# A change to a kernel

A Trainium2 kernel in raw Bass. Each change is traced through the code before it is run; then its result is given, and at the end why.

## The inputs

From the reference program:

~~~python
kernel_name = 'mk_perceiver_d1_seqx_r8_78c792'
~~~

The reference program's inputs, by name, type and shape:

~~~text
x: float32 [16, 64, 512]
ctx_4096: float32 [16, 128, 512]
L0_xattn_Wq: float32 [4096, 512]
L0_xattn_Wk: float32 [1024, 512]
L0_xattn_Wv: float32 [1024, 512]
L0_xattn_Wd: float32 [512, 4096]
L0_attn_Wq: float32 [512, 512]
L0_attn_bq: float32 [512]
L0_attn_Wk: float32 [512, 512]
L0_attn_bk: float32 [512]
L0_attn_Wv: float32 [512, 512]
L0_attn_bv: float32 [512]
L0_attn_Wo: float32 [512, 512]
L0_attn_bo: float32 [512]
L0_ffn_W_base: float32 [512, 512]
L0_ffn_b_base: float32 [512]
L0_ffn_W_gate: float32 [8, 512]
L0_ffn_W_thr: float32 [1, 512]
L0_ffn_b_thr: float32 [1]
L0_ffn_A: float32 [8, 16, 512]
L0_ffn_B: float32 [8, 512, 16]
~~~

## The kernel

This version passes the check below. Parts that the changes do not touch are left out, as marked.

~~~python
from contextlib import ExitStack
import concourse.bass as bass
from concourse import mybir
F32 = mybir.dt.float32
F32R = mybir.dt.float32r
ALU = mybir.AluOpType
ACT = mybir.ActivationFunctionType
AXX = mybir.AxisListType.X
P = 128
B, S, D = 16, 64, 512
KT = D // P
TOK = B * S
NT = TOK // P
# ... lines 14 to 16 left out
NKV = 8
REP = 4
SH = 32
SD = D // SH
# ... lines 21 to 25 left out
S_SCALE = float(SD) ** -0.5
# ... lines 27 to 29 left out
SCH = 4
NSU = 2 * KT
UNITS = [(0, 0), (1, 0), (0, 1), (1, 1), (2, 0), (3, 0), (2, 1), (3, 1)]
WARM_UP = 16
C_ID, C_COS, C_SIN, C_MASK, C_PAR = 0, 128, 192, 256, 320
# ... lines 35 to 47 left out
def build(nc, x, ctxT, w_k, w_v, w_q, w_d, w_s, w_o, w_b, w_ag, w_eb, consts, bias_cols, bias_rows, b_thr,
          kscr, vscr, out):
    es = ExitStack()
    with es:
# ... lines 52 to 79 left out
        qr = sb(xs, "qr", [P, B, REP, S])
        kr = sb(xs, "kr", [P, B, S])
# ... lines 82 to 123 left out
        kb[0] = sb(ss, "kb0", [P, HB, 2, S])
        qm[0] = sb(ss, "qm0", [P, HB, 2, S])
        vts = sb(ss, "vts", [P, HALF])
        vc[0] = sb(ss, "vc0", [P, HB, 2, 64])
        kb[1] = sb(ss, "kb1", [P, HB, 2, S])
        qm[1] = sb(ss, "qm1", [P, HB, 2, S])
# ... lines 130 to 137 left out
        osel = [sb(ss, f"osel{i}", [P, 2 * S]) for i in range(2)]
# ... lines 139 to 164 left out
        pj, sc, tp, pv = pb("pj"), pb("sc"), pb("tp"), pb("pv")
# ... lines 166 to 183 left out
        x_done = sem("x_done")
# ... lines 185 to 189 left out
        scored, masked, maxed, subbed = sem("scored"), sem("masked"), sem("maxed"), sem("subbed")
# ... lines 191 to 194 left out
        ln_hi, ln2_lo, ln3_lo = sem("ln_hi"), sem("ln2_lo"), sem("ln3_lo")
        proj, pj_act = sem("proj"), sem("pj_act")
        zeroed, bq_done = sem("zeroed"), sem("bq_done")
        vt_t, vc_done = sem("vt_t"), sem("vc_done")
# ... lines 199 to 206 left out
        def rep(ap, n):
            return ap.unsqueeze(1).to_broadcast([ap.shape[0], n, S])
        def per_group(ap, n):
            return ap.unsqueeze(2).to_broadcast([P, n, S])
        mask3 = rep(cst[:, C_MASK:C_MASK + S], 8)
        mask4 = cst[:, C_MASK:C_MASK + S].unsqueeze(1).unsqueeze(1).to_broadcast([P, 2, 4, S])
        pv4 = pv[:, :, :].rearrange("p a (n q) -> p a n q", q=S)
        def by_bank(t, c):
            return t[:, c, :, :].rearrange("p n (a q) -> p a n q", q=S)
        N_SM = 4 * NKV
        N_SS = SCH * NSU
        XD0 = 7
        N_PAIR = 2 * NKV
        k_bank = [pj[:, 0, :], pj[:, 1, :], tp[:, 0, :], tp[:, 1, :]]
        A_BANK, B_BANK, C_BANK, T_BANK = pj[:, 0, :], pj[:, 1, :], tp[:, 1, :], tp[:, 0, :]
        O_BANK = [B_BANK, sc[:, 0, :], sc[:, 1, :], B_BANK, sc[:, 0, :], sc[:, 1, :], B_BANK, C_BANK]
        O6_BANK = [B_BANK, sc[:, 0, :], sc[:, 1, :], B_BANK, sc[:, 0, :], A_BANK, B_BANK, C_BANK]
# ... lines 224 to 226 left out
        x7src = [xblock(0, 0), xblock(1, 0), xblock(1, 1), xblock(0, 0), xblock(1, 1), xblock(0, 1), xblock(1, 0)]
        def x7b(i, hl):
            return x7[:, i, hl, :].rearrange("p (k t) -> p k t", k=2)
        def q_out(p, k):
            r, h = RES[k]
            return qr[:, h * HB:(h + 1) * HB, 2 * p + r, :]
        def bs(ap):
            return ap.rearrange("p (b s) -> p b s", s=S)
        late = []
        for t in range(KT):
            late.append((w_s[t, :, 0:1024], ws[t][:, 0, :, 0:256], ws[t][:, 1, :, 0:256], 256))
            late.append((w_s[t, :, 1024:1536], ws[t][:, 0, :, 256:384], ws[t][:, 1, :, 256:384], 128))
        for i in range(2):
            late.append((w_o[:, i * 1024:(i + 1) * 1024], woh[:, 2 * i:2 * i + 2, :], wol[:, 2 * i:2 * i + 2, :], D))
        N_SELF = len(late)
        for i in range(2):
            late.append((w_b[:, i * 1024:(i + 1) * 1024], wbh[:, 2 * i:2 * i + 2, :], wbl[:, 2 * i:2 * i + 2, :], D))
        late.append((w_eb, weh[:, :].unsqueeze(1), wel[:, :].unsqueeze(1), D))
        LATE_AT = {4: 1, 5: 4, 6: 8, 7: 10, 8: 16, 9: 20}
        BIAS_AT = (6, 7, 11, 12, 14, 15, 18, 19)
        OUT_AT = N_SS - 6
        OUT_SHARE = 6
        def late_raw(i):
            width = late[i][3]
            n = late[i][1].shape[1]
            return raw2[i % 2][:, 0:n * width].rearrange("p (k c) -> p k c", k=n)
# ... lines 253 to 259 stand in the diff
            if n < NT:
                return cq[n % 2][:, :]
            return ((t1[1], sw[1], t1[0], sw[0]), sm4)[n // NT - 1][n % 4][:, :]
        def fin_bank(i):
            return (pj, pv, tp)[i // 2 % 3][:, i % 2, :]
        def ri(m, k):
            return Q0 + 4 * m + k
        FIRST = [(0, 0), (1, 0), (0, 2), (1, 2), (0, 1), (1, 1), (0, 3), (1, 3)]
        FIRST_DVE = (5, 7)
        block = es.enter_context(nc.Block())
        @block.sync
        def _(sp):
            def load_x(i):
                sp.dma_start(X[:, 2 * i:2 * i + 2, :], x[:, 2 * i:2 * i + 2, :]).then_inc(s_x[i], 16)
            def load_ctx(half, i):
                c = slice(half * HALF, (half + 1) * HALF)
                sp.dma_start(cT[:, 2 * i:2 * i + 2, c], ctxT[:, 2 * i:2 * i + 2, c]).then_inc(s_ctx[2 * half + i], 16)
            def load_piece(j):
                sp.dma_start(raw2[j % 2], piece_src[j]).then_inc(s_w[j % 2], 16)
            def spill_k(ki):
                g, h = K_TILES[ki]
                sp.wait_ge(rope, ki + 1)
                sp.dma_start(kscr[g, :, h * HALF:(h + 1) * HALF], kst[ki % 2][:, :]).then_inc(s_ks[ki % 2], 16)
            def spill_v(vi):
                sp.wait_ge(vcp, vi + 1)
                g = 4 * (vi // NT)
                sp.dma_start(vscr[g:g + 4, :, vi % NT, :].rearrange("g p d -> p g d"),
# ... lines 287 to 339 left out
            sp.wait_ge(x_done, XD0)
            load_q(1, 0, raw8b)
            def head(g, last):
# ... lines 343 to 345 left out
                sp.wait_ge(scored, 4 * g + 4)
# ... lines 347 to 357 left out
            with sp.Fori(0, NKV - 2) as g:
# ... lines 359 to 367 left out
            head(NKV - 2, True)
            late_load(2)
            late_load(3)
            sp.wait_ge(wd_lo, 2 * NKV)
# ... lines 372 to 374 left out
            sp.wait_ge(proj, ST * NSU)
# ... lines 376 to 384 left out
        def _(pool):
# ... lines 386 to 395 left out
            def rope_sin(par, n):
                pool.wait_ge(swp, n + 1)
                pool.tensor_tensor(bs(sw[par][:, :]), bs(sw[par][:, :]), rep(cst[:, C_SIN:C_SIN + S], HB),
                                   ALU.mult).then_inc(sin_done, 1)
            def rope_add(par, n, o):
                pool.wait_ge(t1_done, n + 1)
                pool.wait_ge(sin_done, n + 1)
                pool.tensor_tensor(o, bs(t1[par][:, :]), bs(sw[par][:, :]), ALU.add).then_inc(rope, 1)
# ... lines 404 to 414 left out
            def subtract_max(n, c):
                pool.wait_ge(maxed, n + 1)
                s3 = bs(sm4[c][:, :])
                pool.tensor_tensor(s3, s3, per_group(mx[:, c, :], 8), ALU.subtract).then_inc(subbed, 1)
            def normalise(n, c):
                pool.wait_ge(recd, n + 1)
                s3 = bs(sm4[c][:, :])
                pool.tensor_tensor(s3, s3, per_group(rz[:, c, :], 8), ALU.mult).then_inc(normed, 1)
# ... lines 423 to 437 left out
            def head(g, n, more, first=False):
                for c in range(2):
                    subtract_max(4 * g + c, c)
                for c in range(2):
                    normalise(4 * g + c, c)
                for c in range(2, 4):
                    subtract_max(4 * g + c, c)
                for p in range(2):
# ... lines 446 to 450 left out
                    if p == 0:
                        for c in range(2, 4):
                            normalise(4 * g + c, c)
# ... lines 454 to 456 left out
            with pool.Fori(1, NKV - 2) as g:
                head(g, g + 1, True)
            head(NKV - 2, NKV - 1, False)
# ... lines 460 to 463 left out
                t, h = UNITS[v]
                pool.wait_ge(o_hi, v + 1)
                pool.tensor_tensor(al[:, t, h * HALF:(h + 1) * HALF], ot[v % 2][:, :],
                                   ah[:, t, h * HALF:(h + 1) * HALF].bitcast(F32),
                                   ALU.subtract).then_inc(o_lo, 1)
            q = 4 * (NKV - 1)
            subtract_max(q, 0)
            subtract_max(q + 1, 1)
            normalise(q, 0)
            normalise(q + 1, 1)
            subtract_max(q + 2, 2)
            subtract_max(q + 3, 3)
            normalise(q + 2, 2)
            normalise(q + 3, 3)
            late_lo(0)
            late_lo(1)
            late_lo(2)
            pool.wait_ge(stp, 7 * N_PAIR)
            pool.memset(kb[0][:, :, :, :], 0.0).then_inc(zeroed, 1)
            late_lo(3)
            ln_pow(2)
            pool.wait_ge(outx, 8 * NKV)
            for t in (kb[1], vc[0], vc[1]):
                pool.memset(t[:, :, :, :], 0.0).then_inc(zeroed, 1)
            ln_pow(3)
            subtract_max(N_SM, 0)
# ... lines 490 to 501 stand in the diff
                if n in BIAS_AT:
                    i = BIAS_AT.index(n)
                    if i == 0:
                        pool.wait_ge(s_row, 16)
                        pool.wait_ge(ln_xn, 2 * NT)
                    pool.tensor_tensor(X[:, i, :], X[:, i, :], brow_o[:, :], ALU.add).then_inc(xbo, 1)
                if v and c == (1 if v == NSU - 2 else 2):
                    split_out(v - 1)
            split_out(NSU - 1)
            ln_pow(4)
            for i in range(N_SELF, len(late)):
                late_lo(i)
            ln_pow(5)
            pool.wait_ge(s_row2, 32)
            for i in range(NT):
                pool.wait_ge(ln_xn, 2 * NT + i + 1)
                pool.tensor_tensor(X[:, i, :], X[:, i, :], brow_b[:, :], ALU.add).then_inc(xbo, 1)
        @block.scalar
        def _(act):
            def hi(src, dst, s):
                act.activation(dst, src, ACT.Copy).then_inc(s, 1)
            def piece_hi(j):
                act.wait_ge(s_w[j % 2], 16 * (j // 2 + 1))
                hi(raw2[j % 2].rearrange("p (k c) -> p k c", k=pieces[j].shape[2]), pieces[j][:, 0], phi)
            def ctx_hi(half, ks):
                c = slice(half * HALF, (half + 1) * HALF)
# ... lines 528 to 531 left out
            def swap(par, src):
                act.activation(sw[par][0:64, :], src[64:128, :], ACT.Copy)
                act.activation(sw[par][64:128, :], src[0:64, :], ACT.Copy).then_inc(swp, 1)
# ... lines 535 to 543 left out
            def v_copy(vi):
# ... lines 545 to 547 left out
                act.activation(vst[vi % 2][:, :], pv[:, vi % 2, :], ACT.Copy).then_inc(vcp, 1)
# ... lines 549 to 601 left out
            def swap_q(par, n, k, src, ready):
# ... lines 603 to 607 left out
                swap(par, src)
# ... lines 609 to 623 left out
            def exp(n, c, scale):
                act.wait_ge(subbed, n + 1)
                act.activation(sm4[c][:, :], sm4[c][:, :], ACT.Exp, scale=scale).then_inc(exped, 1)
# ... lines 627 to 635 left out
            def head(g, n, more, first=False):
# ... lines 637 to 640 left out
                exp(q, 0, X_SCALE)
                part_copy(pc, 14 * n + 1, A_BANK)
                exp(q + 1, 1, X_SCALE)
# ... lines 644 to 648 left out
                exp(q + 2, 2, X_SCALE)
                p_copy(q, 0)
                part_copy(pc, 14 * n + 4, C_BANK)
                exp(q + 3, 3, X_SCALE)
# ... lines 653 to 680 left out
            with act.Fori(1, NKV - 2) as g:
                head(g, g + 1, True)
            head(NKV - 2, NKV - 1, False)
# ... lines 684 to 701 left out
            def q_tile(v):
# ... lines 703 to 705 left out
                for par in range(2):
                    last = act.activation(qm[v % 2][:, :, par, :], src, ACT.Identity,
                                          bias=bqm[:, par, t:t + 1], scale=cst[:, C_PAR + par:C_PAR + par + 1])
# ... lines 709 to 712 left out
            def pt_copy(n):
                act.wait_ge(pt_t, n + 1)
                act.activation(pts[n % 2][:, :], tp[:, n % 2, :], ACT.Copy).then_inc(pt_done, 1)
            def out_hi(v):
                t, h = UNITS[v]
                act.wait_ge(ssel, SCH * v + SCH)
                hi(ot[v % 2][:, :], ah[:, t, h * HALF:(h + 1) * HALF], o_hi)
            q, g = 4 * (NKV - 1), NKV - 1
            exp(q, 0, X_SCALE)
            exp(q + 1, 1, X_SCALE)
            p_copy(q, 0)
            exp(q + 2, 2, X_SCALE)
            exp(q + 3, 3, X_SCALE)
# ... lines 726 to 728 left out
            late_hi(1)
            act.wait_ge(s_cols, 32)
            for par in range(2):
                act.activation(bqm[:, par, :], bcol[:, 0, :], ACT.Copy,
                               scale=cst[:, C_PAR + par:C_PAR + par + 1]).then_inc(bq_done, 1)
            c_hi(q + 1, 1)
            p_copy(q + 2, 2)
            late_hi(2)
            p_copy(q + 3, 3)
            late_hi(3)
            c_hi(q + 2, 2)
            c_hi(q + 3, 3)
            for n in range(NT, NT + 4):
                ln_hi_tile(n)
            act.wait_ge(bq_done, 2)
            act.wait_ge(zeroed, 1)
            k_tile(0)
            q_tile(0)
            v_tile(0)
            exp(N_SM, 0, S_SCALE)
            act.wait_ge(zeroed, 2)
            k_tile(1)
            exp(N_SM + 1, 1, S_SCALE)
            q_tile(1)
            for n in range(NT + 4, 2 * NT):
                ln_hi_tile(n)
# ... lines 755 to 763 stand in the diff
                if c == 1 and v:
                    out_hi(v - 1)
                if c == 1 and 0 < v < NSU - 1:
                    v_tile(v + 1)
                elif c >= 2 and v + 2 < NSU:
                    (k_tile if c == 2 else q_tile)(v + 2)
                if n >= N_SS - 2:
                    late_hi(N_SELF + n - N_SS + 2)
            out_hi(NSU - 1)
            for n in range(2 * NT, 3 * NT):
                ln_hi_tile(n, xf)
                if n == 2 * NT + 3:
                    late_hi(len(late) - 1)
            act.wait_ge(gate, 3)
            act.activation(ge[:, :, :], ge[:, :, :], ACT.Exp)
            act.activation(gt[:, :], gt[:, :], ACT.Exp, scale=-1.0).then_inc(gexp, 1)
            for i in range(2):
                act.wait_ge(hw_t, i + 1)
                hi(sc[:, i, :], hth[:, i * 512:(i + 1) * 512], hw_hi)
        @block.vector
        def _(dve):
            seq = [0]
            def link(ins):
                seq[0] += 1
                ins.then_inc(dve_seq, 1)
                dve.wait_ge(dve_seq, seq[0])
# ... lines 790 to 810 left out
            def ln_apply(n):
# ... lines 812 to 817 left out
                elif n == NT:
                    dve.wait_ge(rope, Q0 + 8 * NKV)
                elif n >= NT + 4:
                    dve.wait_ge(ln_t, n - 3)
                if n == 2 * NT:
                    dve.wait_ge(pt_t, N_SS)
                dve.tensor_scalar(ln_tmp(n), X[:, i, :], mv[:, i, 0:1], rstd[:, i:i + 1],
                                  ALU.subtract, ALU.mult).then_inc(ln_xn, 1)
            def ln_lo(n):
                i = n % NT
                dve.wait_ge(ln_hi, n - NT + 1)
                dve.tensor_tensor(xl[:, :, i * P:(i + 1) * P], ln_bank(n).rearrange("p (k t) -> p k t", k=KT),
                                  xh[:, :, i * P:(i + 1) * P].bitcast(F32),
                                  ALU.subtract).then_inc(ln2_lo if n < 2 * NT else ln3_lo, 1)
            def ln_half(first):
                ln_apply(first)
                for n in range(first + 1, first + 4):
                    ln_apply(n)
                    ln_lo(n - 1)
                ln_lo(first + 3)
# ... lines 838 to 847 left out
            def t1_mul(par, n, src):
                dve.wait_ge(rope, n - 1)
                dve.tensor_tensor(bs(t1[par][:, :]), bs(src), rep(cst[:, C_COS:C_COS + S], HB),
                                  ALU.mult).then_inc(t1_done, 1)
            def t1_k(ki):
# ... lines 853 to 855 left out
                dve.tensor_tensor(bs(t1[ki % 2][:, :]), bs(k_bank[ki % 4]), rep(cst[:, C_COS:C_COS + S], HB),
                                  ALU.mult).then_inc(t1_done, 1)
            def block_lo(i):
                dve.wait_ge(x7hi, i + 1)
                dve.tensor_tensor(x7b(i, 1), x7src[i], x7b(i, 0).bitcast(F32), ALU.subtract).then_inc(x_done, 1)
# ... lines 861 to 880 left out
            def c_add(par, products, copies, was, bank, copy):
# ... lines 882 to 884 left out
                dve.tensor_tensor(cq[par][:, :], bank, copy[:, :], ALU.add).then_inc(cadd, 1)
# ... lines 886 to 922 left out
            A2, C2 = B_BANK, pv[:, 0, :]
# ... lines 924 to 928 left out
            w7_sum(3, raw8b)
            for p, a in enumerate((A_BANK, A2)):
                dve.wait_ge(stp, 9 + p)
                t1_mul(p, Q0 + 2 + p, a)
            for p, (c, copy) in enumerate(((C_BANK, pc), (C2, pcb))):
                c_add(p, 11 + p, 5 + p, Q0 + 1 + p, c, copy)
                dve.wait_ge(cadd, 3 + p)
                t1_mul(p, Q0 + 4 + p, cq[p][:, :])
            c_add(0, 13, 3, Q0 + 5, C_BANK, u2)
            dve.wait_ge(t1_done, Q0 + 6)
            c_add(1, 14, 4, Q0 + 6, C2, u2b)
            dve.wait_ge(cadd, 5)
            t1_mul(0, Q0 + 6, cq[0][:, :])
            w7_lo(2, 0, 0)
            rope_add(5)
            dve.wait_ge(cadd, 6)
            t1_mul(1, Q0 + 7, cq[1][:, :])
            w7_lo(2, 0, 1)
            rope_add(7)
            for i in range(2):
                dve.wait_ge(s_vs[i], 16 * NVT // 2)
            def mask_max(n, c):
                s3 = bs(sm4[c][:, :])
                dve.wait_ge(scored, n + 1)
                dve.tensor_tensor(s3, bs(sc[:, c % 2, :]), mask3, ALU.add).then_inc(masked, 1)
                dve.wait_ge(masked, n + 1)
# ... lines 955 to 963 stand in the diff
            def sum_rec(n, c):
                dve.wait_ge(exped, n + 1)
                dve.tensor_reduce(zs[:, c, :], bs(sm4[c][:, :]), AXX, ALU.add).then_inc(summed, 1)
                dve.wait_ge(summed, n + 1)
                dve.reciprocal(rz[:, c, :], zs[:, c, :]).then_inc(recd, 1)
            def c_lo(q, c):
                dve.wait_ge(pv_hi, q + 1)
                dve.tensor_tensor(by_bank(cl, c % 2), pv4, by_bank(ch, c % 2).bitcast(F32),
                                  ALU.subtract).then_inc(pv_lo, 1)
            def wd_split(g, i, h, lo):
                dve.wait_ge(wd_hi, 2 * g + i + 1)
                c = slice(2 * i, 2 * i + 2)
                dve.tensor_tensor(lo[:, c].rearrange("p k c -> p (k c)"), rawd[i][:, :],
                                  h[:, c].rearrange("p k c -> p (k c)").bitcast(F32), ALU.subtract).then_inc(wd_lo, 1)
            def out_add(g, j, banks=O_BANK):
                dve.wait_ge(outx, 8 * g + j + 1)
                dve.tensor_tensor(X[:, j, :], X[:, j, :], banks[j], ALU.add).then_inc(x_done, 1)
            def head(g, n, more, first=False):
                q = 4 * g
                def c_mix(p, k):
                    m = 2 * n + p
                    if k == 0:
                        c_add(p, 7 * m + 2, 3 * m + 1, Q0 + 7 if first and p == 0 else ri(m - 1, 1) + 1, C_BANK, pc)
                    elif k == 1:
                        c_add((p + 1) % 2, 7 * m + 5, 3 * m + 3, ri(m - 1, 3) + 1, A_BANK, pc)
                    else:
# ... lines 990 to 1001 left out
                sum_rec(q, 0)
                c_mix(0, 0)
                sum_rec(q + 1, 1)
# ... lines 1005 to 1019 left out
                sum_rec(q + 2, 2)
                sum_rec(q + 3, 3)
# ... lines 1022 to 1045 left out
            with dve.Fori(1, NKV - 2) as g:
                head(g, g + 1, True)
            head(NKV - 2, NKV - 1, False)
            def out_stats(i):
                dve.wait_ge(x_done, XD0 + 8 * (NKV - 1) + i + 1)
                ln_stats(i)
            q, g = 4 * (NKV - 1), NKV - 1
# ... lines 1053 to 1056 left out
            sum_rec(q, 0)
            sum_rec(q + 1, 1)
# ... lines 1059 to 1061 left out
            sum_rec(q + 2, 2)
            out_add(g - 1, 6)
            sum_rec(q + 3, 3)
# ... lines 1065 to 1084 left out
            for n in range(NT, NT + 4):
                ln_lo(n)
# ... lines 1087 to 1093 left out
            mask_max_s(0)
            ln_apply(NT + 4)
            mask_max_s(1)
            ln_apply(NT + 5)
            sum_rec(N_SM, 0)
            ln_apply(NT + 6)
            sum_rec(N_SM + 1, 1)
            ln_apply(NT + 7)
            def vc_copy(v):
                h = v % 2
                dve.wait_ge(vt_t, v + 1)
                src = tp[:, 0, :].rearrange("p (b t j d) -> p b t j d", b=4, t=2, j=2)
                dst = vc[h][:, :, :, :].rearrange("p (b o) t c -> p b o t c", o=2)
                for j in range(2):
                    for odd in range(2):
                        last = dve.tensor_copy(dst[64 * j:64 * j + 64, :, odd, :, 32 * j:32 * j + 32],
                                               src[64 * odd:64 * odd + 64, :, :, j, :])
                last.then_inc(vc_done, 1)
            def select_out(n):
                v, c = n // SCH, n % SCH
                t, h = UNITS[v]
                src = pv[:, n % 2, 0:256].rearrange("p (b r q) -> p b r q", b=2, r=2)
                dve.wait_ge(spv, n + 1)
                if n >= 2:
                    dve.wait_ge(ssel, n - 1)
                o3 = osel[n % 2][:, :].rearrange("p (b q) -> p b q", q=S)
                dve.tensor_scalar(o3, src[:, :, 0, :], cst[:, C_PAR:C_PAR + 1], bcol[:, 2, t:t + 1],
                                  ALU.mult, ALU.add).then_inc(ssel1, 1)
                dve.wait_ge(ssel1, n + 1)
                if c == 0 and v >= 2:
                    dve.wait_ge(o_lo, v - 1)
                dve.scalar_tensor_tensor(ot[v % 2][:, c * P:(c + 1) * P].rearrange("p (b q) -> p b q", q=S),
                                         src[:, :, 1, :], cst[:, C_PAR + 1:C_PAR + 2], o3,
                                         ALU.mult, ALU.add).then_inc(ssel, 1)
            def out_add_s(i):
                dve.wait_ge(outp, i + 1)
                dve.wait_ge(xbo, i + 1)
                dve.tensor_tensor(X[:, i, :], X[:, i, :], pj[:, i % 2, :], ALU.add).then_inc(sadd, 1)
                dve.wait_ge(sadd, i + 1)
                ln_stats(i)
# ... lines 1134 to 1157 stand in the diff
            for n in range(2 * NT, 2 * NT + 4):
                ln_apply(n)
            out_add_s(4)
            out_add_s(5)
            for n in range(2 * NT, 2 * NT + 4):
                ln_lo(n)
            out_add_s(6)
            out_add_s(7)
            ln_eps(1)
            def hg_copy(i):
                dve.wait_ge(hg_t, i + 1)
                dve.tensor_copy(hg[:, 2 * i:2 * i + 2, :],
                                sc[:, i % 2, 0:2 * (P + NG)].rearrange("p (a c) -> p a c", a=2)).then_inc(hg_c, 1)
            hg_copy(0)
            hg_copy(1)
            ln_half(2 * NT + 4)
            hg_copy(2)
            hg_copy(3)
            dve.wait_ge(hg_c, 4)
            logits = hg[:, :, P:P + NE]
            def per_e(ap):
                return ap.unsqueeze(2).to_broadcast([P, NT, NE])
            dve.tensor_reduce(gm[:, :], logits, AXX, ALU.max).then_inc(gate, 1)
            dve.wait_ge(gate, 1)
            dve.tensor_tensor(ge[:, :, :], logits, per_e(gm[:, :]), ALU.subtract).then_inc(gate, 1)
            dve.wait_ge(s_cols, 32)
            dve.tensor_scalar(gt[:, :], hg[:, :, P + NE], bthr[:, 0:1], None, ALU.add).then_inc(gate, 1)
# ... lines 1185 to 1204 left out
            for i in range(2):
                dve.wait_ge(hw_hi, i + 1)
                dve.tensor_tensor(htl[:, i * 512:(i + 1) * 512], sc[:, i, :],
# ... lines 1208 to 1213 left out
        def _(pe):
# ... lines 1215 to 1248 left out
            def v_tile(vi):
# ... lines 1250 to 1254 left out
                for k in range(KT):
                    for part, (a, r) in enumerate(((cxh, 0), (cxh, 1), (cxl, 0))):
                        last = pe.matmul(pv[:, vi % 2, :], a[:, k, tok], wv[gg][:, r, k, :],
# ... lines 1258 to 1272 left out
            for _ in range(WARM_UP):
                pe.matmul(pv[:, 0, :], x7[:, 0, 0, 0:P], x7[:, 0, 0, P:640], start=True, stop=True)
# ... lines 1275 to 1282 left out
            A2, C2 = B_BANK, pv[:, 0, :]
            pe.wait_ge(t1_done, NKT)
            pe.wait_ge(swp, NKT)
            for p, (a, c) in enumerate(((A_BANK, C_BANK), (A2, C2))):
                pe.wait_ge(wlo, 2 + 2 * p)
                pe.wait_ge(x_done, 2)
# ... lines 1289 to 1292 left out
            for p, a in enumerate((A_BANK, A2)):
                pe.wait_ge(x_done, 5)
                pe.wait_ge(pcp, 1 + p)
                product(a, p, W_S2, X_T2, False, False).then_inc(stp, 1)
            for p, a in enumerate((A_BANK, A2)):
                pe.wait_ge(x_done, 6)
                pe.wait_ge(pcp, 3 + p)
                product(a, p, W_S3, X_T3, False, False).then_inc(stp, 1)
            for p, a in enumerate((A_BANK, A2)):
                pe.wait_ge(x_done, 7)
# ... lines 1303 to 1310 left out
            def scores_x(g, j, held=False):
                h, c = j // 2, j % 2
                if h == 1:
                    pe.wait_ge(masked, 4 * g + j - 1)
                else:
                    pe.wait_ge(x_done, XD0 + 8 * g - 3 + (0 if held else c))
                for b in range(4):
                    bb = 8 * h + 4 * c + b
                    for hp in range(2):
                        blk = (b // 2 * 2 + hp) * 2 + b % 2
                        for r in range(2):
                            last = pe.matmul(sc[64 * r:64 * r + 64, c, blk * S:(blk + 1) * S],
                                             qr[:, bb, 2 * hp + r, :], kr[:, bb, :], start=True, stop=True)
                last.then_inc(scored, 1)
# ... lines 1325 to 1329 left out
            def pv_x(g, j):
# ... lines 1331 to 1336 left out
                for bp in range(2):
                    for bo in range(2):
                        rows, cols = slice(64 * bo, 64 * bo + 64), slice(bp * 256, (bp + 1) * 256)
                        last = pe.matmul(pv[:, bo, cols], vv[rows, 4 * h + 2 * c + bp, :], pt[c][rows, cols],
                                         start=True, stop=True)
                last.then_inc(pv_t, 1)
            def out_x(g, j, banks=O_BANK, wh=wdh, wl=wdl):
# ... lines 1344 to 1346 left out
                c, at = i // 2, i % 2 * REP
                for r in range(REP):
                    if j == 0 and r % 2 == 0:
                        pe.wait_ge(wd_lo, 2 * g + r // 2 + 1)
                    for part, (a, w) in enumerate(((ch, wh), (cl, wh), (ch, wl))):
                        last = pe.matmul(banks[j], a[:, c, at + r, :], w[:, r, :],
                                         start=(r == 0 and part == 0), stop=(r == REP - 1 and part == 2))
                last.then_inc(outx, 1)
            def head(g, n, more, first=False):
# ... lines 1356 to 1358 left out
                def added(j):
                    pe.wait_ge(x_done, XD0 + 8 * g + j + 1)
# ... lines 1361 to 1393 left out
                pe.wait_ge(masked, 4 * g + 3)
# ... lines 1395 to 1397 left out
                pe.wait_ge(masked, 4 * g + 4)
# ... lines 1399 to 1423 left out
            with pe.Fori(1, NKV - 2) as g:
                head(g, g + 1, True)
            head(NKV - 2, NKV - 1, False)
            def proj_s(v, tile, first=0, end=3 * KT):
# ... lines 1428 to 1433 left out
                for m in range(first, end):
                    i, part = m // 3, m % 3
                    if k == 0:
                        i, part = (m // 2, m % 2 * 2) if m < 2 * KT else (m - 2 * KT, 1)
                        if m == 2 * KT:
                            pe.wait_ge(ln2_lo, 4)
# ... lines 1440 to 1443 left out
            def proj_s_free(k, t, h, tile):
                if k == 0:
                    pe.wait_ge(ln_hi, 4)
                    pe.wait_ge(x_done, XD0 + 8 * NKV - 3)
                elif k == 1:
                    pe.wait_ge(x_done, XD0 + 8 * NKV - 1)
                elif k == 2 * ST:
                    pe.wait_ge(ln2_lo, NT)
                if k >= 2:
                    pe.wait_ge(pj_act, k - 1)
                if h == 0:
                    pe.wait_ge(llo, 2 * t + (2 if tile == 1 else 1))
            def proj_s_share(v, c):
                tiles = ([(v + 1, 2)] if 0 < v < NSU - 1 else []) + ([(v + 2, 0), (v + 2, 1)] if v + 2 < NSU else [])
                cuts = {3: (0, 9, 18, 27, 36), 2: (0, 0, 8, 16, 24), 1: (0, 6, 12, 12, 12), 0: (0,) * 5}[len(tiles)]
                for i, (n, tile) in enumerate(tiles):
                    first, end = (min(max(cuts[c + j] - 3 * KT * i, 0), 3 * KT) for j in range(2))
                    if first < end:
                        proj_s(n, tile, first, end)
            def v_transposes_s(v):
                pe.wait_ge(pj_act, ST * v + 3)
                if v:
                    pe.wait_ge(pt_done, SCH * (v - 1) + 3)
                for b in range(4):
                    last = pe.transpose(tp[:, 0, b * P:(b + 1) * P], vts[:, b * P:(b + 1) * P], ident)
                last.then_inc(vt_t, 1)
            def scores_s(n):
                v, c = n // SCH, n % SCH
# ... lines 1472 to 1484 stand in the diff
                pe.wait_ge(normed, N_SM + n + 1)
                if n == 0:
                    pe.wait_ge(vc_done, 1)
                elif n % SCH == 0:
                    pe.wait_ge(vc_done, n // SCH + 1)
                if n >= 2:
                    pe.wait_ge(pt_done, n - 1)
                for i in range(4):
                    last = pe.transpose(tp[:, n % 2, i * P:(i + 1) * P], sm4[n % 4][:, i * P:(i + 1) * P], ident)
                last.then_inc(pt_t, 1)
            def pv_s(n):
                v, c = n // SCH, n % SCH
                h = v % 2
                pe.wait_ge(pt_done, n + 1)
                if n >= 2:
                    pe.wait_ge(ssel, n - 1)
                for b in range(2):
                    for t in range(2):
                        last = pe.matmul(pv[64 * t:64 * t + 64, n % 2, b * P:(b + 1) * P],
                                         vc[h][:, 2 * c + b, t, :],
                                         pts[n % 2][:, (2 * t + b) * P:(2 * t + b + 1) * P], start=True, stop=True)
                last.then_inc(spv, 1)
            def ln2(i):
                if i < 2:
                    pe.wait_ge(masked, N_SM - 1 + i)
                elif i < 4:
                    pe.wait_ge(pv_lo, N_SM)
# ... lines 1512 to 1520 stand in the diff
            g = NKV - 1
            last7 = (O7_BANK, wd7h, wd7l)
            pe.wait_ge(rope, Q0 + 8 * NKV)
            pe.wait_ge(s_kr, 16 * NKV)
            scores_x(g, 0, True)
            scores_x(g, 1, True)
            out_x(g - 1, 5, O6_BANK)
            scores_x(g, 2)
            scores_x(g, 3)
            p_transposes(g, 0)
            added(g - 1, 3)
            out_x(g - 1, 6, O6_BANK)
            pe.wait_ge(tp_c, 4 * g + 1)
            p_transposes(g, 1)
            pv_x(g, 0)
            pe.wait_ge(cadd, 3 * N_PAIR)
            out_x(g - 1, 7, O6_BANK)
            pv_x(g, 1)
            p_transposes(g, 2)
            added(g - 1, 6)
            out_x(g, 0, *last7)
            pe.wait_ge(tp_c, 4 * g + 3)
            p_transposes(g, 3)
            out_x(g, 1, *last7)
            pv_x(g, 2)
            added(g - 1, 7)
            out_x(g, 2, *last7)
            added(g, 0)
            out_x(g, 3, *last7)
            pv_x(g, 3)
            added(g, 1)
            out_x(g, 4, *last7)
            added(g, 2)
            out_x(g, 5, *last7)
            ln2(0)
            ln2(1)
            added(g, 3)
            out_x(g, 6, *last7)
            ln2(2)
            ln2(3)
            added(g, 5)
            out_x(g, 7, *last7)
            proj_s(0, 0)
            proj_s(0, 1)
            proj_s(0, 2)
            scores_s(0)
            proj_s(1, 0)
            scores_s(1)
# ... lines 1569 to 1574 stand in the diff
            def ln3(i):
                if i == 0:
                    pe.wait_ge(masked, N_SM + N_SS)
                elif i >= 4:
                    pe.wait_ge(ln3_lo, i - 1)
                ln_tile(2 * NT + i)
            def out_s(i, first=0, end=3 * KT):
                if first == 0:
                    out_s_free(i)
                tok = slice(i * P, (i + 1) * P)
                for m in range(first, end):
                    k, part = m // 3, m % 3
                    if i == 4:
                        k, part = (m // 2, m % 2) if m < 2 * KT else (m - 2 * KT, 2)
                        if m == 2 * KT:
                            pe.wait_ge(o_lo, NSU)
                    last = pe.matmul(pj[:, i % 2, :], (al if part == 2 else ah)[:, k, tok],
                                     (wol if part == 1 else woh)[:, k, :], start=(m == 0), stop=(m == 3 * KT - 1))
                if end == 3 * KT:
                    last.then_inc(outp, 1)
            def out_s_free(i):
                if i == 0:
                    pe.wait_ge(llo, N_SELF)
                    pe.wait_ge(o_lo, NSU - 2)
                if i == 4:
                    pe.wait_ge(o_hi, NSU)
                if i < 2:
# ... lines 1602 to 1621 stand in the diff
                if i in (0, 2):
                    pe.wait_ge(ln3_lo, 1 + i // 2)
                pe.wait_ge(ln_hi, NT + i + 1)
                if i % 2 == 0 and i >= 4:
                    pe.wait_ge(hg_c, i // 2 - 1)
                o = sc[:, i // 2 % 2, (i % 2) * (P + NG):(i % 2 + 1) * (P + NG)]
                for k in range(KT):
                    last = pe.matmul(o, xf[:, k, i * P:(i + 1) * P], wag[:, k, :], start=(k == 0), stop=(k == KT - 1))
                if i % 2:
                    last.then_inc(hg_t, 1)
            def base(i):
                pe.wait_ge(llo, len(late))
                if i < 2:
                    pe.wait_ge(sadd, 7 + i)
                elif i < 4:
                    pe.wait_ge(ssel, N_SS)
                elif i < 6:
                    pe.wait_ge(ln3_lo, NT)
                else:
                    pe.wait_ge(fin, i - 5)
                pe.wait_ge(ln3_lo, i + 1)
                tok = slice(i * P, (i + 1) * P)
                m = 0
                for k in range(KT):
                    for w, r in ((xh, wbh), (xh, wbl), (xl, wbh)):
                        pe.matmul(fin_bank(i), w[:, k, tok], r[:, k, :], start=(m == 0), stop=False)
                        m += 1
# ... lines 1649 to 1655 left out
            out_s(3)
            out_s(4)
            out_s(5)
            for i in range(4):
                ln3(i)
            out_s(6)
            hidden(0)
            hidden(1)
            out_s(7)
# ... lines 1665 to 1679 left out
            for i in range(NT):
                pe.wait_ge(hw_done, i + 1)
                last = pe.transpose(sc[:, i // 4, (i % 4) * P:(i % 4 + 1) * P], hw[:, i, :], ident)
# ... lines 1683 to 1689 left out
def kernel(x, ctx_4096, L0_xattn_Wq, L0_xattn_Wk, L0_xattn_Wv, L0_xattn_Wd, L0_attn_Wq, L0_attn_bq,
# ... lines 1691 to 1700 left out
    ang = (np.arange(S, dtype=np.float32)[None, :] * inv.astype(np.float32)[:, None]).astype(np.float32)
    consts[:, C_COS:C_COS + S] = np.concatenate([np.cos(ang), np.cos(ang)], 0)
    consts[:, C_SIN:C_SIN + S] = np.concatenate([-np.sin(ang), np.sin(ang)], 0)
    row = np.arange(P)[:, None] % S
    consts[:, C_MASK:C_MASK + S] = np.where(np.arange(S)[None, :] <= row, 0.0, NEG)
# ... lines 1706 to 1710 left out
    ctxT = A(ctx_4096)[:, :S, :].reshape(TOK, KT, P).transpose(2, 1, 0)
# ... lines 1712 to 1716 left out
    w_q = np.empty((NKV, 2, P, 1024), np.float32)
    w_d = np.empty((NKV, 2, P, 2 * D), np.float32)
    for g in range(NKV):
# ... lines 1720 to 1745 left out
    kscr = nc.dram_tensor("kscr", (NKV, P, TOK), F32, kind="Internal").ap()
    vscr = nc.dram_tensor("vscr", (NKV, P, HB, DH), F32, kind="Internal").ap()
    build(nc, *args, kscr, vscr, out)
    r = run_bass_kernel_spmd(nc, [arrays], core_ids=[0])
    return r.results[0]["out"].reshape(P, NT, D).transpose(1, 0, 2).reshape(B, S, D)
~~~

## The check

Each version is built for the chip and then run in the instruction-level simulator with its race detector on. The run must end, and the outputs must be finite and agree with the reference within bounds. A version can fail by a data race, a semaphore race, a deadlock, NaN or inf, wrong values, a read of memory that it has not written, or a refusal by the build. The simulator fills memory that was never written with NaN and refuses most reads of bytes that still belong to an earlier tile.

## Change 1, to the kernel above

~~~diff
--- before.py
+++ after.py
@@ -253,7 +253,7 @@
         def ln_bank(n):
             if n < NT:
                 return sc[:, n % 2, :]
-            t, b = (((sc, 0), (sc, 1), (pv, 0), (pv, 1)), ((pv, 0), (pv, 1), (sc, 1), (tp, 1)),
+            t, b = (((sc, 0), (sc, 1), (pv, 0), (pv, 1)), ((pv, 0), (pv, 1), (tp, 1), (tp, 0)),
                     ((sc, 0), (sc, 1), (tp, 0), (tp, 1)), ((tp, 0), (tp, 1), (tp, 0), (tp, 1)))[n // 4 - 2][n % 4]
             return t[:, b, :]
         def ln_tmp(n):
@@ -490,12 +490,16 @@
             subtract_max(N_SM + 1, 1)
             normalise(N_SM, 0)
             normalise(N_SM + 1, 1)
+            subtract_max(N_SM + 2, 2)
+            subtract_max(N_SM + 3, 3)
             for n in range(N_SS):
                 v, c = n // SCH, n % SCH
-                if n + 2 < N_SS:
-                    subtract_max(N_SM + n + 2, (n + 2) % 4)
-                if 1 <= n and n + 1 < N_SS:
-                    normalise(N_SM + n + 1, (n + 1) % 4)
+                if n % 2 == 0 and n + 2 < N_SS:
+                    normalise(N_SM + n + 2, (n + 2) % 4)
+                    normalise(N_SM + n + 3, (n + 3) % 4)
+                if n % 2 and n + 3 < N_SS:
+                    subtract_max(N_SM + n + 3, (n + 3) % 4)
+                    subtract_max(N_SM + n + 4, n % 4)
                 for i, at in LATE_AT.items():
                     if at == n:
                         late_lo(i)
@@ -755,9 +759,12 @@
             v_tile(1)
             for n in range(N_SS):
                 v, c = n // SCH, n % SCH
-                pt_copy(n)
-                if n + 2 < N_SS:
-                    exp(N_SM + n + 2, (n + 2) % 4, S_SCALE)
+                if n % 2 == 0:
+                    pt_copy(n)
+                    pt_copy(n + 1)
+                    if n + 2 < N_SS:
+                        exp(N_SM + n + 2, (n + 2) % 4, S_SCALE)
+                        exp(N_SM + n + 3, (n + 3) % 4, S_SCALE)
                 for i, at in LATE_AT.items():
                     if at == n + 1:
                         late_hi(i)
@@ -955,9 +962,9 @@
                 dve.tensor_reduce(mx[:, c, :], s3, AXX, ALU.max).then_inc(maxed, 1)
             def mask_max_s(n):
                 c = n % 4
-                dve.wait_ge(scored, N_SM + n + 1)
+                dve.wait_ge(scored, N_SM + n // 2 * 2 + 2)
                 dve.tensor_tensor(sm4[c][:, :].rearrange("p (a n s) -> p a n s", a=2, s=S),
-                                  sc[:, :, 0:256].rearrange("p a (n s) -> p a n s", s=S), mask4,
+                                  sc[:, :, n % 2 * 256:n % 2 * 256 + 256].rearrange("p a (n s) -> p a n s", s=S), mask4,
                                   ALU.add).then_inc(masked, 1)
                 dve.wait_ge(masked, N_SM + n + 1)
                 dve.tensor_reduce(mx[:, c, :], bs(sm4[c][:, :]), AXX, ALU.max).then_inc(maxed, 1)
@@ -1134,24 +1141,26 @@
             dve.wait_ge(zeroed, 3)
             vc_copy(0)
             mask_max_s(2)
-            for n in range(N_SS):
-                v, c = n // SCH, n % SCH
-                if 1 <= n and n + 1 < N_SS:
-                    sum_rec(N_SM + n + 1, (n + 1) % 4)
-                if n in (OUT_AT + 3, OUT_AT + 5):
-                    out_add_s((n - OUT_AT - 3) // 2)
-                if n == 0:
-                    for i in range(NT + 4, 2 * NT):
-                        ln_lo(i)
-                else:
-                    select_out(n - 1)
-                if c == 3 and v + 1 < NSU:
+            mask_max_s(3)
+            for i in range(NT + 4, 2 * NT):
+                ln_lo(i)
+            for m in range(N_SS // 2):
+                v, c = 2 * m // SCH, 2 * m % SCH
+                pair = (2 * m, 2 * m + 1)
+                for n in pair:
+                    if n + 2 < N_SS:
+                        sum_rec(N_SM + n + 2, (n + 2) % 4)
+                if 2 * m in (OUT_AT + 2, OUT_AT + 4):
+                    out_add_s((2 * m - OUT_AT - 2) // 2)
+                if c == 2 and v + 1 < NSU:
                     if v == 0:
                         dve.wait_ge(zeroed, 4)
                     vc_copy(v + 1)
-                if n + 3 < N_SS:
-                    mask_max_s(n + 3)
-            select_out(N_SS - 1)
+                for n in pair:
+                    if n + 4 < N_SS:
+                        mask_max_s(n + 4)
+                for n in pair:
+                    select_out(n)
             out_add_s(2)
             out_add_s(3)
             ln_eps(0)
@@ -1472,13 +1481,14 @@
                 h = v % 2
                 if c == 0:
                     pe.wait_ge(pj_act, ST * v + 2)
-                pe.wait_ge(masked, N_SM + n)
+                pe.wait_ge(masked, N_SM + n // 2 * 2)
+                at = n % 2 * 2
                 for b in range(2):
                     bb = 2 * c + b
                     for par in range(2):
                         for r in range(2):
                             rows = slice(64 * r, 64 * r + 64)
-                            last = pe.matmul(sc[64 * par:64 * par + 64, r, b * P:(b + 1) * P],
+                            last = pe.matmul(sc[64 * par:64 * par + 64, r, (at + b) * P:(at + b + 1) * P],
                                              qm[h][rows, bb, par, :], kb[h][rows, bb, :, :], start=True, stop=True)
                 last.then_inc(scored, 1)
             def p_transposes_s(n):
@@ -1512,9 +1522,9 @@
                 elif i < 6:
                     pe.wait_ge(ln2_lo, i - 1)
                 elif i == 6:
-                    pe.wait_ge(masked, N_SM + 3)
+                    pe.wait_ge(x_done, XD0 + 8 * NKV)
                 else:
-                    pe.wait_ge(x_done, XD0 + 8 * NKV)
+                    pe.wait_ge(vc_done, 1)
                 ln_tile(NT + i)
             def added(g, j):
                 pe.wait_ge(x_done, XD0 + 8 * g + j + 1)
@@ -1569,6 +1579,7 @@
             v_transposes_s(0)
             proj_s(1, 1)
             scores_s(2)
+            scores_s(3)
             for i in range(4, 8):
                 ln2(i)
             proj_s(1, 2)
@@ -1602,20 +1613,25 @@
                     pe.wait_ge(pj_act, ST * NSU - 1 + i)
                 else:
                     pe.wait_ge(sadd, i - 1)
-            for n in range(N_SS):
-                v, c = n // SCH, n % SCH
-                p_transposes_s(n)
+            pe.wait_ge(ln2_lo, NT)
+            for m in range(N_SS // 2):
+                pair = (2 * m, 2 * m + 1)
+                v, c = 2 * m // SCH, 2 * m % SCH
+                for n in pair:
+                    p_transposes_s(n)
                 proj_s_share(v, c)
-                if n == 0:
-                    pe.wait_ge(ln2_lo, NT)
-                if n + 3 < N_SS:
-                    scores_s(n + 3)
-                if n >= OUT_AT:
-                    m = OUT_SHARE * (n - OUT_AT)
-                    out_s(m // (3 * KT), m % (3 * KT), m % (3 * KT) + OUT_SHARE)
-                pv_s(n)
                 if c == 2 and v + 1 < NSU:
                     v_transposes_s(v + 1)
+                proj_s_share(v, c + 1)
+                for n in pair:
+                    if n >= OUT_AT:
+                        at = OUT_SHARE * (n - OUT_AT)
+                        out_s(at // (3 * KT), at % (3 * KT), at % (3 * KT) + OUT_SHARE)
+                for n in pair:
+                    if n + 4 < N_SS:
+                        scores_s(n + 4)
+                for n in pair:
+                    pv_s(n)
             def hidden(i):
                 if i == 0:
                     pe.wait_ge(s_row2, 32)
~~~

### Trace

**1. Hunks in order.**
- `ln_bank`: the banks for n=14,15 go from (sc1, tp1) to (tp1, tp0).
- Pool: subtract_max 2 and 3 are hoisted before the loop; normalise moves to even trips and subtract_max to odd trips (`subbed`, `normed`, sm4, mx, rz).
- ACT: pt_copy and exp run in pairs on even trips (pts, tp, `pt_done`, `exped`).
- `mask_max_s`: waits for the pair's scores and reads columns 0:256 or 256:512 of both sc banks.
- DVE loop: paired, 16 trips; vc_copy, out_add_s, mask_max_s and select_out are re-ordered.
- `scores_s`: waits by pair and writes the column half `at`.
- `ln2`: i=6 waits `x_done`, i=7 waits `vc_done`.
- PE prologue: scores_s(3) added; the ln2_lo wait is hoisted above the loop.
- PE loop: paired, with scores now n+4.

**2. LN banks.** Tile 14 goes into tp1 and tile 15 into tp0. Who still reads them? tp1 is C_BANK, read by the last out_add; `pe.wait_ge(x_done, XD0 + 8 * NKV)` (71) covers it. tp0 holds v_transposes_s(0), read by `vc_copy(0)`; `pe.wait_ge(vc_done, 1)` covers that. p_transposes_s(0) and (1) later reuse tp0 and tp1, and the hoisted `pe.wait_ge(ln2_lo, NT)` stands first. ln_lo(15) follows ln_hi(15), so both readers are done. pv0 and pv1 are protected for pv_s(0) by the same wait. The removed wait on masked N_SM+3 protected only sc1, which these tiles no longer use.

**3. Prologue cycle?** `mask_max_s(0)` now needs scored N_SM+2. PE runs scores_s(0), proj_s(1,0), scores_s(1). scores_s(1) waits masked N_SM+0 only, and proj k=3 waits pj_act 2, which ACT gives through k_tile(0) and q_tile(0) before `exp(N_SM, 0, ...)`. So mask 0 can fire. scores_s(2) and (3) wait masked N_SM+2, set by masks 0 and 1. DVE reaches mask 2 after vc_copy(0), which needs vt_t 1; PE issues that before proj_s(1,1). ln2(7) waits vc_done, and vc_copy(0) does not depend on ln2(4..7): ln_apply(15) needs ln_t 12, which is tile 11. ln_lo(12..15) come after mask 3, whose scores precede ln2 on PE. ACT's ln_hi(12..15) precede v_tile(1), and PE's proj_s(1,2) follows ln2(7). No cycle.

**4. sc columns.** Even n writes columns 0–255 and odd n 256–511, in banks r=0,1: `(at + b) * P` has a maximum of 3*128+128=512, exactly one bank. Row tile r writes bank r only, so two row tiles never share a bank. Can PE write a bank while DVE reads it? Mask n waits `n // 2 * 2 + 2`, so both halves are complete. The next pair waits masked `N_SM + n // 2 * 2`: for n=4 and 5 that is N_SM+4, masks 0..3. The Trainium skill warns that the bank and quadrant count, not the address; this pair-wide handshake satisfies that, since PE never enters sc while a mask is outstanding. Each matmul is start and stop, so clearing bits across the bank harms no open sum.

**5. sm4 slots.** mask_max_s(n+4) overwrites sm4[n%4]. For m=0, masks 4 and 5 wait scored N_SM+6. PE issues scores_s(4) and (5) after p_transposes 0 and 1; the skill states that matmuls start and complete in program order, so the reads of sm4[0] and [1] are done. The last, m=13, writes slots 30%4=2 and 31%4=3 after transposes 26 and 27. mx and rz of the same slot were read before `normed`, which those transposes waited on.

**6. Pool counts.** Before the loop: subtract 0,1, normalise 0,1, subtract 2,3. Then n=0: normalise 2,3; n=1: subtract 4,5 (slots 0 and `n % 4`=1). n=27: subtract 30,31; n=28: normalise 30,31. Each semaphore rises in index order. exp 2,3 on ACT at n=0 wait subbed N_SM+3 and +4, already issued; exp 4,5 at n=2 follow pool n=1.

**7. Steady trip, m=4 (n=8,9; v=2).** PE: p_transposes 8 and 9 need normed from pool n=6, and vc_done 3. That is vc_copy(2), at DVE 2m=6, fed by v_transposes_s(2) at PE m=3. p_transposes(9) waits pt_done 8, ACT's previous pair. ACT's pt_copy(9) can therefore precede exp 10 without a cycle. Then scores 12 and 13 wait masked N_SM+12, made by DVE m=3. DVE: sum_rec 10,11; mask 12,13; select 8,9, with pv_s(8) after the scores on PE. select_out(8) waits o_lo 1: split_out(0) at pool n=6, from out_hi(0) at ACT n=5. Closed.

**8. pts, pv, tp0.** pt_copy(10) overwrites pts[0], read by pv_s(8); p_transposes(10) follows pv_s(9) on PE, so pt_t covers it. pv_s(n) waits ssel n-1, that is select n-2. v_transposes_s(v+1) at n=4v+2 waits pt_done 4v+3, so pt_copy(4v+2) has left tp0. vc[(v+1)%2] was last read by pv_s(4v-1), behind select_out(4v+1).

**9. Could shares pulled earlier starve?** For v=1..5, tile (v+1,2) ends at share c=1, in the pair 4v, and v_tile(v+1) is at ACT n=4v+1. v_transposes at 4v+2 asks pj_act 3v+6: met. Share c=3 comes after it, and needs the same 3v+6 for (v+2,1). For v=0, pj_act 6 is reached by v_tile(1). Weights: (4,0) starts in pair 8 with llo 5 (late_lo(4), pool n=1); (5,1) in pair 14 with llo 8 (late_lo(7), n=10). kb and qm: unit v's scores end in PE pair 4v-2, before ACT's k_tile(v+2) at 4v+2. The waits inside k_tile are left out.

**10. Tail.** OUT_AT=26. m=13 does all of out_s(0): llo 10 (late_lo(9), n=20), o_lo 6 (split_out(5), n=25, from ssel 24 at DVE m=11), pj_act 23. None needs m=13's DVE work. out_add_s(0) runs at 2m=28, with outp 1 from m=13; out_add_s(1) at 30, outp 2 from m=14. out_s(2) at m=15 waits sadd 1, met at m=14; out_s(3) waits sadd 2, met at m=15. After the loop, ln3(0) waits masked N_SM+32, and ln_apply(16) waits pt_t 32 before taking sm4. select_out(31) is inside the loop.

**11. Weighing.** No hunk leaves an unordered pair or a cycle. The riskiest new access is LN tile 15 in tp0, between vc_copy(0) and p_transposes_s(0); `pe.wait_ge(vc_done, 1)` and the hoisted `pe.wait_ge(ln2_lo, NT)` close it. The remaining risk lies in the left-out waits of k_tile, q_tile and v_tile. The forecast is a pass.

Verdict before the run: it passes the check (chance of passing: 88 in 100).

### Result

The version passed the check. It also gave the right result on a Trainium2 chip.

## Why change 1 passed

A near version failed with a data race:

~~~text
PsumBankConflict: PSUM bank conflict (core 0): DVE READ(sc) and the earlier PE WRITE(sc) both use PSUM bank 2, partitions 0-31, and nothing orders them: the earlier instruction is PE instruction #2713 and engine DVE is only synchronized with PE instructions through #2700.
Prior Instruction I-5289 :  PE Matmult wait:S[masked]>=32 out=[dt.float32@sc_set+256:[[1024, 64], [1, 128]]] in=[dt.float32@kb0_set+256:[[1024, 64], [1, 128]], dt.float32@qm0_set+256:[[1024, 64], [1, 64]]] start_tensor_calc=True stop_tensor_calc=True tile_size=(64, 64) tile_position=(0, 0) 
[cut]
~~~

From that version to this one:

~~~diff
--- before.py
+++ after.py
@@ -963,5 +963,5 @@
             def mask_max_s(n):
                 c = n % 4
-                dve.wait_ge(scored, N_SM + n + 1)
+                dve.wait_ge(scored, N_SM + n // 2 * 2 + 2)
                 dve.tensor_tensor(sm4[c][:, :].rearrange("p (a n s) -> p a n s", a=2, s=S),
                                   sc[:, :, n % 2 * 256:n % 2 * 256 + 256].rearrange("p a (n s) -> p a n s", s=S), mask4,
@@ -1145,22 +1145,21 @@
             for i in range(NT + 4, 2 * NT):
                 ln_lo(i)
-            for n in range(N_SS):
-                v, c = n // SCH, n % SCH
-                if 1 <= n and n + 1 < N_SS:
-                    sum_rec(N_SM + n + 1, (n + 1) % 4)
-                if n in (OUT_AT + 3, OUT_AT + 5):
-                    out_add_s((n - OUT_AT - 3) // 2)
-                if n == 0:
-                    for i in range(NT + 4, 2 * NT):
-                        ln_lo(i)
-                else:
-                    select_out(n - 1)
-                if c == 3 and v + 1 < NSU:
+            for m in range(N_SS // 2):
+                v, c = 2 * m // SCH, 2 * m % SCH
+                pair = (2 * m, 2 * m + 1)
+                for n in pair:
+                    if n + 2 < N_SS:
+                        sum_rec(N_SM + n + 2, (n + 2) % 4)
+                if 2 * m in (OUT_AT + 2, OUT_AT + 4):
+                    out_add_s((2 * m - OUT_AT - 2) // 2)
+                if c == 2 and v + 1 < NSU:
                     if v == 0:
                         dve.wait_ge(zeroed, 4)
                     vc_copy(v + 1)
-                if n + 3 < N_SS:
-                    mask_max_s(n + 3)
-            select_out(N_SS - 1)
+                for n in pair:
+                    if n + 4 < N_SS:
+                        mask_max_s(n + 4)
+                for n in pair:
+                    select_out(n)
             out_add_s(2)
             out_add_s(3)
@@ -1483,5 +1482,5 @@
                 if c == 0:
                     pe.wait_ge(pj_act, ST * v + 2)
-                pe.wait_ge(masked, N_SM + max(n - 1, 0))
+                pe.wait_ge(masked, N_SM + n // 2 * 2)
                 at = n % 2 * 2
                 for b in range(2):
~~~

The place most easily broken is the pairing of `sc`. Even and odd `scores_s(n)` now write different column halves of the same two banks, so disjoint columns do not separate the PE from the DVE. The Trainium skill (PSUM) supplies the rule: two engines must be kept apart by bank and quadrant, not by address. The code keeps to it with two pair-wide waits. `dve.wait_ge(scored, N_SM + n // 2 * 2 + 2)` holds a mask until both halves are written. `pe.wait_ge(masked, N_SM + n // 2 * 2)` holds the next pair until all earlier masks have read.

The near version had `dve.wait_ge(scored, N_SM + n + 1)`. The message's PE write waits `S[masked]>=32` and starts at `sc_set+256`, which is `scores_s(1)` with `at` 2. The message cuts the DVE reader's text, but it is `mask_max_s(0)`, released by scored 33 after `scores_s(0)` only: every later mask waits for at least scored 34, which covers this write. For n=1 the PE wait is masked 32 in both versions, so the DVE wait is what cures the printed pair. The PE line differs only at even n from 2 on: for n=2, `max(n - 1, 0)` asked for mask 0 only, leaving mask 1 free to read while `scores_s(2)` writes; not run separately. The near version's DVE loop was still unpaired too, but `mask_max_s(0)` stands before that loop.

In the kernel before the change, `masked, N_SM + n` and `scored, N_SM + n + 1` made the engines alternate strictly.

The trace in hindsight. The forecast was right. Step 4 decided it: it asked whether the PE can write a bank under a DVE read, and closed that with both pair-wide waits; the near version's conflict confirms that question.

Step 9 is false in "Share c=3 comes after it, and needs the same 3v+6 for (v+2,1)". With cuts (0, 9, 18, 27, 36), share c=2 already issues products 0 to 2 of (v+2,1), before `v_transposes_s(v+1)`. The value 3v+6 stands, and `v_tile(v+1)` at ACT n=4v+1 supplies it.

Steps 9 and 11 rest partly on left-out waits in `k_tile`, `q_tile` and `v_tile`; the run settles that doubt for this version.

To carry over. When score tiles are paired into column halves of one PSUM bank, check that the reader waits for the whole pair's writes and that the next pair's writer waits for all earlier reads, because the conflict is by bank and quadrant.
